# A change to a kernel

A Trainium2 kernel in raw Bass. Each change is traced through the code before it is run; then its result is given, and at the end why.

## The inputs

The reference program's inputs, by name, type and shape:

~~~text
L0_attn_x: float32 [4, 1024, 128]
L0_attn_Wq: float32 [128, 128]
L0_attn_bq: float32 [128]
L0_attn_Wk: float32 [128, 128]
L0_attn_bk: float32 [128]
L0_attn_Wv: float32 [128, 128]
L0_attn_bv: float32 [128]
L0_attn_Wo: float32 [128, 128]
L0_attn_bo: float32 [128]
L0_ffn_centroids: float32 [8, 128]
L0_ffn_ln_g: float32 [8, 128]
L0_ffn_ln_b: float32 [8, 128]
L0_ffn_W1: float32 [8, 128, 512]
L0_ffn_b1: float32 [8, 512]
L0_ffn_W2: float32 [8, 512, 128]
L0_ffn_b2: float32 [8, 128]
L1_attn_Wq: float32 [128, 1024]
L1_attn_Wk: float32 [128, 1024]
L1_attn_Wv: float32 [128, 1024]
L1_attn_Wproj: float32 [1024, 128]
L1_attn_q_rms_w: float32 [64]
L1_attn_k_rms_w: float32 [64]
L1_attn_omega: float32 [16]
L1_attn_u: float32 [16, 64]
L1_ffn_w1_w: float32 [512, 128]
L1_ffn_w1_s: float32 [512]
L1_ffn_w2_w: float32 [512, 128]
L1_ffn_w2_s: float32 [512]
L1_ffn_h1_w: float32 [512, 512]
L1_ffn_h1_s: float32 [512]
L1_ffn_h2_w: float32 [512, 512]
L1_ffn_h2_s: float32 [512]
L1_ffn_w3_w: float32 [128, 512]
L1_ffn_w3_s: float32 [128]
~~~

## The kernel

This version passes the check below. Parts that the changes do not touch are left out, as marked.

~~~python
from contextlib import ExitStack
from itertools import chain
import numpy as np
import concourse.bass as bass
from concourse import mybir
from concourse.alu_op_type import AluOpType as ALU
ACT = mybir.ActivationFunctionType
AX = mybir.AxisListType
F32 = mybir.dt.float32
F32R = mybir.dt.float32r
BF16 = mybir.dt.bfloat16
P = 128
BANK = 512
CHUNK = 512
TILES = CHUNK // P
EPS = 1e-5
POS = 64
MAXROW = 68
MASKED = -1e30
class Lane:
    def __init__(self, nc, engine, name, per):
        self.sem, self.engine, self.per, self.base, self.n = nc.alloc_semaphore(name), engine, per, per, 0
        if per:
            engine.sem_inc(self.sem, per)
    def begin(self, it):
        self.base, self.n = it * self.per + self.per, 0
    def did(self, instruction, k=1):
        instruction.then_inc(self.sem, k)
        self.n += k
        return self.n
    def need(self, engine, number):
        if not (isinstance(self.base, int) and self.base + number == 0):
            engine.wait_ge(self.sem, self.base + number)
def settle(*lanes):
    found, said = [x.n for x in lanes], [x.per for x in lanes]
    assert found == said, (found, said)
def interleave(main, side, n_main, n_side):
    given, left = 0.0, 0
    for n, _ in enumerate(main):
        given += n_side / n_main
        while left < given and next(side, "end") != "end":
            left += 1
        if left < given:
            left = given
    for _ in side:
        pass
def barrier(nc):
    nc.all_engine_barrier()
def sbuf(nc, ctx, name, shape, dt=F32):
    return ctx.enter_context(nc.sbuf_tensor(name, shape, dt))
def attention(nc, ps, const, tag, qh, ql, kh, kl, extra, v_of, y_of, groups, heads, seq):
    NB = 4
    W = seq
    IT = seq // P
    HC = seq // BANK
    two = ql is not None and heads == 2
    wide = P // heads
    R = 4 * heads if heads > 2 else 12
    units = [(c, j) for c in range(HC) for j in range((c + 1) * BANK // P)]
    U = len(units) * heads
    assert U % R == 0 and HC == 2 and groups % NB == 0
    RING = 3
    rows = [(t, j0) for t in range(IT) for j0 in range(0, (t + 1) * P, BANK)]
    CH = len(rows) * heads
    assert CH % RING == 0 and U % RING == 0
    n_load = len(qh) + len(kh) + 1 + len(extra) + (len(ql) + len(kl) if two else 0)
    with ExitStack() as ctx:
        QA = [sbuf(nc, ctx, f"{tag}QA{b}", [P, heads, W], F32R) for b in range(NB)]
        KA = [sbuf(nc, ctx, f"{tag}KA{b}", [P, heads, W], F32R) for b in range(NB)]
        QB = [sbuf(nc, ctx, f"{tag}QB{b}", [P, heads, W], F32R) for b in range(NB)] if two else None
        KB = [sbuf(nc, ctx, f"{tag}KB{b}", [P, heads, W], F32R) for b in range(NB)] if two else None
        V = [sbuf(nc, ctx, f"{tag}V{b}", [P, IT, P]) for b in range(NB)]
        prob = sbuf(nc, ctx, f"{tag}prob", [P, R, BANK])
        mx = sbuf(nc, ctx, f"{tag}mx", [P, heads, IT])
        mx2 = sbuf(nc, ctx, f"{tag}mx2", [P, heads, IT // 2])
        negT = sbuf(nc, ctx, f"{tag}negT", [heads * IT, NB, P], F32R)
        den = sbuf(nc, ctx, f"{tag}den", [P, BANK])
        rec = sbuf(nc, ctx, f"{tag}rec", [P, TILES * heads])
        recw = sbuf(nc, ctx, f"{tag}recw", [P, TILES * heads, wide])
        recb = sbuf(nc, ctx, f"{tag}recb", [P, BANK])
        oT = sbuf(nc, ctx, f"{tag}oT", [P, HC, BANK])
        S1 = [ps[:, n, :] for n in range(RING)]
        S2 = [ps[:, RING + n, :] for n in range(RING)]
        O = ps[:, 6, :]
        D = ps[:, 7, :]
        ld = [nc.alloc_semaphore(f"{tag}_loaded{b}") for b in range(NB)]
        s1_full = nc.alloc_semaphore(f"{tag}_s1_full")
        s1_free = nc.alloc_semaphore(f"{tag}_s1_free")
        mx_done = nc.alloc_semaphore(f"{tag}_mx_done")
        t_full = nc.alloc_semaphore(f"{tag}_t_full")
        neg_full = nc.alloc_semaphore(f"{tag}_neg_full")
        row_full = [nc.alloc_semaphore(f"{tag}_row_full{b}") for b in range(NB)]
        s2_full = nc.alloc_semaphore(f"{tag}_s2_full")
        p_full = nc.alloc_semaphore(f"{tag}_p_full")
        p_free = nc.alloc_semaphore(f"{tag}_p_free")
        d_copied = nc.alloc_semaphore(f"{tag}_d_copied")
        d_turned = nc.alloc_semaphore(f"{tag}_d_turned")
        r_full = nc.alloc_semaphore(f"{tag}_r_full")
        rb_full = nc.alloc_semaphore(f"{tag}_rb_full")
        rb_copied = nc.alloc_semaphore(f"{tag}_rb_copied")
        o_done = nc.alloc_semaphore(f"{tag}_o_done")
        stored = [nc.alloc_semaphore(f"{tag}_stored{c}") for c in range(HC)]
        setup, zeroed = nc.alloc_semaphore(f"{tag}_setup"), nc.alloc_semaphore(f"{tag}_zeroed")
        nc.vector.sem_inc(s1_free, RING)
        nc.scalar.sem_inc(p_full, RING)
        nc.tensor.sem_inc(p_free, R)
        nc.vector.sem_inc(o_done, 1)
        for c in range(HC):
            nc.vector.sem_inc(stored[c], 16)
        def load(g, b, first=True, second=True):
            parts = []
            if first:
                parts += [(QA, r, s) for r, s in qh] + [(KA, r, s) for r, s in kh]
                if two:
                    parts += [(QB, r, s) for r, s in ql] + [(KB, r, s) for r, s in kl]
            if second:
                parts += [(KA if k else QA, r, s) for k, r, s in extra]
            for buf, (r0, r1), src in parts:
                nc.sync.dma_start(buf[b][r0:r1, :, :].bitcast(F32), src(g)).then_inc(ld[b], 16)
            if first:
                nc.sync.dma_start(V[b][:, :, :], v_of(g)).then_inc(ld[b], 16)
        def loaded(engine, r, b):
            engine.wait_ge(ld[b], (r + 1) * 16 * n_load)
        def maxima(g, r, b, h, t, j0):
            k = h * len(rows) + rows.index((t, j0))
            n = g * CH + k
            if k == 0:
                loaded(nc.tensor, r, b)
                nc.tensor.wait_ge(neg_full, g + 1)
            nc.tensor.wait_ge(s1_free, n + 1)
            j1 = min((t + 1) * P, j0 + BANK)
            s = S1[k % RING]
            diag = j1 == (t + 1) * P
            last = nc.tensor.matmul(s[:, 0:j1 - j0], QA[b][:, h, t * P:(t + 1) * P], KA[b][:, h, j0:j1], start=True, stop=not diag)
            if diag:
                last = nc.tensor.matmul(s[:, t * P - j0:j1 - j0], const["identb"][:, :], const["mask_ij"][:, :],
                                        start=False, stop=True)
            last.then_inc(s1_full, 1)
            nc.vector.wait_ge(s1_full, n + 1)
            to = mx[:, h, t:t + 1] if diag else mx2[:, h, t - IT // 2:t - IT // 2 + 1]
            nc.vector.tensor_reduce(to, s[:, 0:j1 - j0], axis=AX.X, op=ALU.max).then_inc(s1_free, 1)
        def turn_maxima(g, b):
            nc.vector.wait_ge(s1_free, (g + 1) * CH + RING)
            upper = mx[:, :, IT // 2:IT]
            nc.vector.tensor_tensor(upper, upper, mx2[:, :, :], ALU.max).then_inc(mx_done, 1)
            nc.tensor.wait_ge(mx_done, g + 1)
            nc.tensor.transpose(S1[0][0:heads * IT, 0:P], mx[:, :, :].rearrange("p h t -> p (h t)"), const["ident"][:, :]).then_inc(t_full, 1)
            nc.vector.wait_ge(t_full, g + 1)
            nc.vector.tensor_scalar(negT[:, b, :], S1[0][0:heads * IT, 0:P], -1.0, None, ALU.mult).then_inc(neg_full, 1)
            nc.sync.wait_ge(neg_full, g + 2)
            nc.sync.dma_start(QA[b][MAXROW:MAXROW + 1, :, :].bitcast(F32), negT[:, b, :].bitcast(F32)).then_inc(row_full[b], 16)
        def exponentials(g, r, b, u, h):
            c, j = units[u]
            k = u * heads + h
            n = g * U + k
            if k == 0:
                nc.tensor.wait_ge(row_full[b], (r + 1) * 16)
            off = max(0, j * P - c * BANK)
            i0, i1 = c * BANK + off, (c + 1) * BANK
            s = S2[k % RING][:, off:BANK]
            diag = j * P >= c * BANK
            nc.tensor.wait_ge(p_full, n + 1)
            last = nc.tensor.matmul(s, KA[b][:, h, j * P:(j + 1) * P], QA[b][:, h, i0:i1], start=True,
                                    stop=not (two or diag))
            if two:
                last = nc.tensor.matmul(s, KB[b][:, h, j * P:(j + 1) * P], QB[b][:, h, i0:i1], start=False, stop=not diag)
            if diag:
                last = nc.tensor.matmul(S2[k % RING][:, off:off + P], const["identb"][:, :], const["mask_ji"][:, :],
                                        start=False, stop=True)
            last.then_inc(s2_full, 1)
            nc.scalar.wait_ge(s2_full, n + 1)
            nc.scalar.wait_ge(p_free, n + 1)
            nc.scalar.activation(prob[:, k % R, off:BANK], s, ACT.Exp).then_inc(p_full, 1)
        def values(g, b, u):
            c, j = units[u]
            off = max(0, j * P - c * BANK)
            first, final = j == 0, u + 1 == len(units) or units[u + 1][0] != c
            if first:
                nc.tensor.wait_ge(o_done, g * HC + c + 1)
            nc.tensor.wait_ge(p_full, g * U + (u + 1) * heads + RING)
            for h in range(heads):
                k = u * heads + h
                last = nc.tensor.matmul(O[h * wide:(h + 1) * wide, off:BANK], V[b][:, j, h * wide:(h + 1) * wide],
                                        prob[:, k % R, off:BANK], start=first, stop=final)
            if two:
                for m in range(2):
                    for h in range(heads):
                        k = u * heads + h
                        lo, hi = max(off, m * 256), (m + 1) * 256
                        if lo < hi:
                            q = 32 * (h + 2 * m)
                            last = nc.tensor.matmul(D[q:q + 32, lo - m * 256:hi - m * 256], const["ones"][:, 0:32],
                                                    prob[:, k % R, lo:hi], start=first,
                                                    stop=final or (m == 0 and units[u][1] * P - c * BANK == P))
            last.then_inc(p_free, heads)
        def copy_den(g, c):
            done = sum(1 for x in units if x[0] <= c) * heads
            nc.scalar.wait_ge(p_free, g * U + done + R)
            if two:
                nc.scalar.activation(den[:, 0:256], D[:, 0:256], ACT.Copy).then_inc(d_copied, 1)
            else:
                nc.scalar.activation(den[:, :], O, ACT.Copy).then_inc(d_copied, 1)
        def turn_den(g, c):
            nc.tensor.wait_ge(d_copied, g * HC + c + 1)
            for t in range(TILES):
                if two:
                    lhs, rhs = den[:, (t % 2) * P:(t % 2 + 1) * P], const["pick"][:, t // 2 * heads:(t // 2 + 1) * heads]
                else:
                    lhs, rhs = den[:, t * P:(t + 1) * P], const["pick"][:, 0:heads]
                last = nc.tensor.matmul(D[:, t * heads:(t + 1) * heads], lhs, rhs, start=True, stop=True)
            last.then_inc(d_turned, 1)
            nc.vector.wait_ge(d_turned, g * HC + c + 1)
            nc.vector.reciprocal(rec[:, :], D[:, 0:TILES * heads]).then_inc(r_full, 1)
            nc.vector.wait_ge(r_full, (g * HC + c) * 2 + 1)
            nc.vector.tensor_copy(recw[:, :, :], rec[:, :].unsqueeze(2).to_broadcast([P, TILES * heads, wide])).then_inc(r_full, 1)
        def spread(g, c):
            nc.tensor.wait_ge(r_full, (g * HC + c) * 2 + 2)
            for t in range(TILES):
                lhs = recw[:, t * heads:(t + 1) * heads, :].rearrange("p h w -> p (h w)")
                last = nc.tensor.matmul(D[:, t * P:(t + 1) * P], lhs, const["ident"][:, :], start=True, stop=True)
            last.then_inc(rb_full, 1)
            nc.scalar.wait_ge(rb_full, g * HC + c + 1)
            nc.scalar.activation(recb[:, :], D, ACT.Copy).then_inc(rb_copied, 1)
        def normalise(g, c):
            nc.vector.wait_ge(rb_copied, g * HC + c + 1)
            nc.vector.wait_ge(stored[c], (g + 1) * 16)
            nc.vector.tensor_tensor(oT[:, c, :], O, recb[:, :], ALU.mult).then_inc(o_done, 1)
            nc.sync.wait_ge(o_done, g * HC + c + 2)
            nc.sync.dma_start(y_of(g, c), oT[:, c, :]).then_inc(stored[c], 16)
        def step(g, r, b, r2, b2, ahead):
            todo = [(h, t, j0) for h in range(heads) for t, j0 in rows] if ahead else []
            total, given = len(todo), [0]
            weight = [0.0]
            every = len(units) * heads + 10
            def fill(w):
                weight[0] += w
                while todo and given[0] < total * weight[0] / every:
                    maxima(g + 2, r2, b2, *todo.pop(0))
                    given[0] += 1
            def exps(u):
                for h in range(heads):
                    exponentials(g, r, b, u, h)
                    fill(1)
            seam = sum(1 for x in units if x[0] == 0)
            for u in range(len(units)):
                exps(u)
                if u == seam:
                    values(g, b, u - 1)
                    copy_den(g, 0)
                elif u == seam + 1:
                    turn_den(g, 0)
                elif u == seam + 2:
                    spread(g, 0)
                    normalise(g, 0)
                elif u == seam + 3:
                    for x in range(seam, u):
                        values(g, b, x)
                elif u:
                    values(g, b, u - 1)
            fill(1)
            values(g, b, len(units) - 1)
            copy_den(g, 1)
            fill(3)
            turn_den(g, 1)
            fill(3)
            spread(g, 1)
# ... lines 267 to 270 left out
        def load_when_free(g, b):
            nc.sync.wait_ge(p_free, (g - NB + 1) * U + R)
            load(g, b)
        for b in range(NB):
            load(b, b, second=False)
        n = n_zero = 0
        for b in range(NB):
            for buf, pos, engine, copy in ((QA, const["qpos"], nc.vector, nc.vector.tensor_copy), (KA, const["kpos"], nc.gpsimd, nc.scalar.copy)):
                for h in range(heads):
                    copy(buf[b][POS:P, h, :], pos[POS:P, :]).then_inc(setup, 1)
                    n += 1
                if not two:
                    engine.memset(buf[b][32:POS, :, :].bitcast(F32), 0.0).then_inc(setup, 1)
                    n += 1
                    for h in range(0, heads, 2):
                        nc.scalar.dma_start(buf[b][24:32, h:h + 2, :].bitcast(F32), const["zeros"].partition_broadcast(8)).then_inc(zeroed, 16)
                        n_zero += 16
        for engine in (nc.sync, nc.tensor):
# ... lines 289 to 291 left out
        for b in range(NB):
            load(b, b, first=False)
        nc.vector.sem_inc(neg_full, 1)
        for b in range(2):
# ... lines 296 to 311 left out
        barrier(nc)
def layernorm(nc, V, A, x, out, stats, mv, rstd, eps, spare, after):
    V.need(nc.vector, after)
    for t in range(TILES):
# ... lines 316 to 328 left out
    return V.n
def turn(nc, T, A, src, bank, dst, ident):
    for t in range(TILES):
        last = nc.tensor.transpose(bank[:, t * P:(t + 1) * P], src[:, t, :], ident)
    n = T.did(last)
    T.need(nc.scalar, n)
    return A.did(nc.scalar.activation(dst[:, :], bank, ACT.Copy))
def project0(nc, ps, const, ins, scr, tokens, heads):
    scale = float(1.0 / np.sqrt(np.float32(P // heads)))
    PER = {"T": 7, "V": 8, "A": 3}
    with ExitStack() as ctx:
# ... lines 340 to 348 left out
        w_in, x_in, out = (nc.alloc_semaphore(f"p0_{s}") for s in ("w_in", "x_in", "out"))
        T, V, A = Lane(nc, nc.tensor, "p0_T", PER["T"]), Lane(nc, nc.vector, "p0_V", PER["V"]), Lane(nc, nc.scalar, "p0_A", PER["A"])
# ... lines 351 to 393 left out
def middle(nc, ps, const, ins, scr, tokens, experts, hidden, heads, dim):
    PER = {"T": 77, "V": 142, "A": 79}
    KC = 4
    FC = hidden // P
    HD = heads * dim
    PAIRS = HD // P
    with ExitStack() as ctx:
# ... lines 401 to 412 left out
        G = sbuf(nc, ctx, "mG", [P, heads])
        om, om1, slopes = (sbuf(nc, ctx, f"m{n}", [P, heads]) for n in ("om", "om1", "slopes"))
        iota = sbuf(nc, ctx, "miota", [P, TILES, experts])
        eps, spare = sbuf(nc, ctx, "meps", [P, 1]), sbuf(nc, ctx, "mspare", [P, 1])
# ... lines 417 to 435 left out
        sem = lambda n: nc.alloc_semaphore(f"m_{n}")
        w_in, c_in, j_in = sem("w_in"), sem("c_in"), sem("j_in")
# ... lines 438 to 452 left out
        def dve(ins_):
            dv[0] += 1
            ins_.then_inc(s0, 1)
            nc.vector.wait_ge(s0, dv[0])
        def act(ins_):
            ac[0] += 1
            nc.vector.wait_ge(s1, ac[0])
            return ins_
# ... lines 461 to 489 left out
        ident = const["ident"][:, :]
# ... lines 491 to 495 left out
        def tiled(view):
            return view.rearrange("p (t d) -> p t d", d=P)
        def load(c, T, V, A):
            at = bass.ds(c * CHUNK, CHUNK)
            for lane in (T, V, A):
                lane.need(nc.sync, lane.n)
            nc.sync.dma_start(y[:, :, :], scr["y0"][:, at].rearrange("(k p) n -> p k n", p=P)).then_inc(c_in, 16)
            nc.sync.dma_start(x[:, :, :], ins["x"][at, :].rearrange("(t p) d -> p t d", p=P)).then_inc(c_in, 16)
        def before(c, T, V, A):
            V.need(nc.tensor, V.n)
            A.need(nc.tensor, A.n)
            nc.tensor.wait_ge(c_in, c * 32 + 32)
            nc.vector.wait_ge(c_in, c * 32 + 32)
            for t in range(TILES):
                for k in range(KC):
# ... lines 511 to 562 left out
            def scaled(e):
                if e >= 2:
                    T.need(nc.vector, up_at[e - 2])
                xe_at[e] = V.did(nc.vector.tensor_scalar(xe[:, e % 2, :], xnT[:, :], gT[:, e:e + 1], bT[:, e:e + 1], ALU.mult, ALU.add))
# ... lines 567 to 600 left out
        def handover(T, V, A):
            A.need(nc.vector, A.n)
            T.need(nc.vector, T.n)
            V.need(nc.vector, V.n)
            V.did(nc.vector.tensor_copy(acc[:, :, :], accn[:, :, :]))
            V.did(nc.vector.tensor_copy(oh[:, :, :], ohn[:, :, :]))
            V.did(nc.vector.tensor_copy(xnT[:, :], xnTn[:, :]))
        def ending(c, T, V, A):
            nc.vector.wait_ge(out_x, c * 16 + 16)
            n2 = layernorm(nc, V, A, acc, x2, stats, mv, rstd, eps, spare, V.n)
            V.need(nc.sync, n2)
            nc.sync.dma_start(scr["x2"][bass.ds(c * CHUNK, CHUNK), :].rearrange("(t p) d -> p t d", p=P), x2[:, :, :]).then_inc(out_x, 16)
            V.need(nc.tensor, n2)
            A.need(nc.tensor, A.n)
            a = turn(nc, T, A, x2, ps[:, 2, :], xT, ident)
            A.need(nc.tensor, a)
# ... lines 617 to 668 left out
            def transpose(k, half):
                t, kind = items[k]
                if kind == 2:
                    return
                V.need(nc.tensor, out_at[k][1])
                if evac:
                    V.need(nc.tensor, evac[-1])
                else:
                    A.need(nc.tensor, zc)
                for m in range(4):
                    b = half * 4 + m
                    last = nc.tensor.transpose(ps[:, 7, m * P:(m + 1) * P], qk[:, kind, b * P:(b + 1) * P], ident)
                turned[k] = T.did(last)
                if kind == 0 and half == 0:
                    nc.vector.wait_ge(out_qk, c * 64 * TILES + (t + 1) * 64)
                    nc.scalar.wait_ge(out_qk, c * 64 * TILES + (t + 1) * 64)
                T.need(nc.scalar, turned[k])
                wn = (wqn, wkn)[kind]
                view = ps[:, 7, :].rearrange("p (m i) -> p m i", i=P)
                to = slice(half * 4, half * 4 + 4)
                hi = A.did(nc.scalar.activation(high[:, kind, to, :], view, ACT.Copy, scale=wn[:, 0:1]))
                A.need(nc.vector, hi)
                evac.append(V.did(nc.vector.scalar_tensor_tensor(low[:, kind, to, :], view, wn[:, 0:1],
                                                                 high[:, kind, to, :].bitcast(F32), ALU.mult, ALU.subtract)))
                if kind == 1 and half == 1:
                    V.need(nc.sync, evac[-1])
                    for n, name in enumerate(("q1", "k1")):
                        for part, buf in enumerate((high, low)):
                            nc.sync.dma_start(scr[name][part, :, at][:, t * P:(t + 1) * P].rearrange("(k p) i -> p k i", p=P),
                                              buf[:, n, :, :].bitcast(F32)).then_inc(out_qk, 16)
# ... lines 699 to 739 left out
        def step(c, T, V, A, last_post, next_pre):
            if next_pre:
                load(c + 1, T, V, A)
            side = chain(*([after(c - 1, T, V, A)] if last_post else []), *([before(c + 1, T, V, A)] if next_pre else []))
            interleave(moe(T, V, A), side, MOE_YIELDS, (AFTER_YIELDS if last_post else 0) + (BEFORE_YIELDS if next_pre else 0))
            ending(c, T, V, A)
            if next_pre:
                handover(T, V, A)
        MOE_YIELDS, AFTER_YIELDS, BEFORE_YIELDS = 8 * experts, 39, 8
        lanes = lambda tag, t, v, a: (Lane(nc, nc.tensor, f"m{tag}_T", t), Lane(nc, nc.vector, f"m{tag}_V", v), Lane(nc, nc.scalar, f"m{tag}_A", a))
        first = lanes("f", 0, 0, 0)
# ... lines 751 to 756 left out
        T, V, A = lanes("l", PER["T"], PER["V"], PER["A"])
# ... lines 758 to 776 left out
def final(nc, ps, const, ins, scr, result, tokens, hidden, kc):
    PER = {"T": 19, "V": 36, "A": 15}
    FC = hidden // P
    with ExitStack() as ctx:
# ... lines 781 to 785 left out
        eps, spare = sbuf(nc, ctx, "feps", [P, 1]), sbuf(nc, ctx, "fspare", [P, 1])
# ... lines 787 to 791 left out
        w_in, c_in, out, s0 = (nc.alloc_semaphore(f"f_{n}") for n in ("w_in", "c_in", "out", "s0"))
# ... lines 793 to 799 left out
        for e in (nc.tensor, nc.vector, nc.scalar):
            e.wait_ge(w_in, 16 * len(weights))
        nc.sync.sem_inc(out, 16)
        ident = const["ident"][:, :]
        steps = tokens // CHUNK
        def tiled(view):
            return view.rearrange("p (t d) -> p t d", d=P)
        def load(c, T, V, A):
            at = bass.ds(c * CHUNK, CHUNK)
            for lane in (T, V, A):
                lane.need(nc.sync, lane.n)
            nc.sync.dma_start(y[:, :, :], scr["y1"][:, at].rearrange("(k p) n -> p k n", p=P)).then_inc(c_in, 16)
            nc.sync.dma_start(x[:, :, :], scr["x2"][at, :].rearrange("(t p) d -> p t d", p=P)).then_inc(c_in, 16)
        def before(c, T, V, A):
            V.need(nc.tensor, V.n)
            A.need(nc.tensor, A.n)
            nc.tensor.wait_ge(c_in, c * 32 + 32)
            nc.vector.wait_ge(c_in, c * 32 + 32)
            for t in range(TILES):
                for k in range(kc):
# ... lines 820 to 834 left out
            def bank():
                if len(ring) >= 4:
                    lane, n = ring[-4]
                    lane.need(nc.tensor, n)
                return ps[:, len(ring) % 4, :]
# ... lines 840 to 869 left out
        def handover(T, V, A):
            for lane in (A, T, V):
                lane.need(nc.vector, lane.n)
            V.did(nc.vector.tensor_copy(x3l[:, :, :], x3[:, :, :]))
            V.need(nc.vector, V.n)
            V.did(nc.vector.tensor_copy(x3[:, :, :], x3n[:, :, :]))
            V.did(nc.vector.tensor_copy(xT[:, :], xTn[:, :]))
# ... lines 877 to 896 left out
        def step(c, T, V, A, last_post, next_pre):
            if next_pre:
                load(c + 1, T, V, A)
            side = chain(*([after(c - 1, T, V, A)] if last_post else []), *([before(c + 1, T, V, A)] if next_pre else []))
            interleave(network(T, V, A), side, NETWORK_YIELDS, (AFTER_YIELDS if last_post else 0) + (BEFORE_YIELDS if next_pre else 0) + 1)
            handover(T, V, A)
        NETWORK_YIELDS, AFTER_YIELDS, BEFORE_YIELDS = 2 * FC + 4 * FC, 3, 6
# ... lines 904 to 906 left out
        first = lanes("f", 0, 0, 0)
        load(0, *first)
        for _ in before(0, *first):
            pass
        handover(*first)
        step(0, *first, False, True)
        barrier(nc)
        T, V, A = lanes("l", PER["T"], PER["V"], PER["A"])
        with nc.Fori(1, steps - 1) as it:
            for lane in (T, V, A):
                lane.begin(it - 1)
            for e in (nc.sync, nc.tensor, nc.vector, nc.scalar):
                for lane in (T, V, A):
                    if lane.engine is not e:
                        lane.need(e, 0)
            step(it, T, V, A, True, True)
        settle(T, V, A)
        barrier(nc)
        final_lanes = lanes("e", 0, 0, 0)
        step(steps - 1, *final_lanes, True, False)
        for _ in after(steps - 1, *final_lanes):
            pass
        nc.sync.wait_ge(out, 16 * (steps + 1))
def build(nc, ins, result, B, S, upto=5):
# ... lines 931 to 933 left out
    ps = nc.alloc_psum_tensor("ps", [P, 8, BANK], F32)
    def scratch(name, shape):
        return nc.dram_tensor(name, shape, F32, kind="Internal").ap()
    scr = {"q0": scratch("s_q0", [2, P, tokens]), "k0": scratch("s_k0", [2, P, tokens]), "v0": scratch("s_v0", [tokens, 512]),
           "y0": scratch("s_y0", [512, tokens]), "x2": scratch("s_x2", [tokens, P]), "ku": scratch("s_ku", [H1, DIM1]),
           "q1": scratch("s_q1", [2, H1 * DIM1, tokens]), "k1": scratch("s_k1", [2, H1 * DIM1, tokens]),
           "v1": scratch("s_v1", [tokens, H1 * DIM1]), "g1": scratch("s_g1", [4 * H1, tokens]),
           "y1": scratch("s_y1", [H1 * DIM1, tokens]), "zero": scratch("s_zero", [4 * S])}
    with ExitStack() as ctx:
        const = {n: sbuf(nc, ctx, f"c_{n}", s, d) for n, s, d in (
            ("ident", [P, P], F32), ("identb", [P, P], BF16), ("mask_ij", [P, P], BF16), ("mask_ji", [P, P], BF16),
            ("ones", [P, 32], F32), ("pick0", [P, 4], F32), ("pick1", [P, 4], F32))}
        c_in, c_set = nc.alloc_semaphore("c_in"), nc.alloc_semaphore("c_set")
        with ExitStack() as tmp:
            mask, zero = sbuf(nc, tmp, "c_mask", [P, 2, P]), sbuf(nc, tmp, "c_zero", [1, 4 * S])
            for d, s in ((const["ident"][:, :], ins["ident"]), (mask[:, :, :], ins["mask"]), (const["pick0"][:, :], ins["pick0"]),
                         (const["pick1"][:, :], ins["pick1"])):
                nc.sync.dma_start(d, s).then_inc(c_in, 16)
            nc.vector.wait_ge(c_in, 64)
            nc.vector.tensor_copy(const["identb"][:, :], const["ident"][:, :]).then_inc(c_set, 1)
            nc.vector.tensor_copy(const["mask_ij"][:, :], mask[:, 0, :]).then_inc(c_set, 1)
            nc.vector.tensor_copy(const["mask_ji"][:, :], mask[:, 1, :]).then_inc(c_set, 1)
            nc.vector.memset(const["ones"][:, :], 1.0).then_inc(c_set, 1)
            nc.vector.memset(zero[:, :], 0.0).then_inc(c_set, 1)
            nc.sync.wait_ge(c_set, 5)
            nc.sync.dma_start(scr["zero"].rearrange("(a n) -> a n", a=1), zero[:, :]).then_inc(c_in, 16)
            nc.sync.wait_ge(c_in, 80)
            barrier(nc)
        if upto >= 1:
            project0(nc, ps, const, ins, scr, tokens, H0)
        const["zeros"] = scr["zero"].rearrange("(h n) -> h n", n=S)[0:2, :]
        def batch(g, per):
            return g // per, g % per
        def head_rows(src, part, per, heads, dim):
            def of(g):
                b, m = batch(g, per)
                return src[part, bass.ds(m * (heads * dim), heads * dim), bass.ds(b * S, S)].rearrange("(h d) i -> d h i", d=dim)
            return of
        def values_of(src, per):
            def of(g):
                b, m = batch(g, per)
                return src[bass.ds(b * S, S), bass.ds(m * P, P)].rearrange("(t p) n -> p t n", p=P)
            return of
        def out_of(dst, per):
            def of(g, c):
                b, m = batch(g, per)
                return dst[bass.ds(m * P, P), bass.ds(b * S + c * BANK, BANK)]
            return of
        def zeros_for(heads):
            return lambda g: scr["zero"].rearrange("(a h n) -> a h n", a=1, n=S)[:, 0:heads, :]
        if upto >= 2:
            with ExitStack() as pos:
                p_in = nc.alloc_semaphore("a0_p_in")
                const["qpos"], const["kpos"] = sbuf(nc, pos, "c_qpos", [P, S]), sbuf(nc, pos, "c_kpos", [P, S])
                const["pick"] = const["pick0"]
                nc.sync.dma_start(const["qpos"][POS:P, :], ins["qpos"]).then_inc(p_in, 16)
                nc.sync.dma_start(const["kpos"][POS:P, :], ins["kpos0"]).then_inc(p_in, 16)
                nc.vector.wait_ge(p_in, 32)
                nc.scalar.wait_ge(p_in, 32)
                per = H0 // 4
                rows = [head_rows(scr["q0"], part, per, 4, D0) for part in range(2)]
                krows = [head_rows(scr["k0"], part, per, 4, D0) for part in range(2)]
                attention(nc, ps, const, "a0",
                          [((0, 8), rows[0]), ((8, 16), rows[0]), ((16, 24), rows[1])], None,
                          [((0, 8), krows[0]), ((8, 16), krows[1]), ((16, 24), krows[0])], None,
                          [(False, (MAXROW, MAXROW + 1), zeros_for(4))], values_of(scr["v0"], per), out_of(scr["y0"], per), B * per, 4, S)
        if upto >= 3:
            middle(nc, ps, const, ins, scr, tokens, 8, 512, H1, DIM1)
        if upto >= 4:
            with ExitStack() as pos:
                p_in = nc.alloc_semaphore("a1_p_in")
                const["qpos"], const["kpos"] = sbuf(nc, pos, "c_qpos1", [P, S]), sbuf(nc, pos, "c_kpos1", [P, S])
                const["pick"] = const["pick1"]
                nc.sync.dma_start(const["qpos"][POS:P, :], ins["qpos"]).then_inc(p_in, 16)
                nc.sync.dma_start(const["kpos"][POS:P, :], ins["kpos1"]).then_inc(p_in, 16)
                nc.vector.wait_ge(p_in, 32)
                nc.scalar.wait_ge(p_in, 32)
                per = H1 // 2
                q = [head_rows(scr["q1"], part, per, 2, DIM1) for part in range(2)]
                k = [head_rows(scr["k1"], part, per, 2, DIM1) for part in range(2)]
                def slopes_of(g):
                    b, m = batch(g, per)
                    return scr["g1"].rearrange("(a h) n -> a h n", a=4)[:, bass.ds(m * 2, 2), bass.ds(b * S, S)]
                attention(nc, ps, const, "a1", [((0, 64), q[0])], [((0, 64), q[0]), ((64, 128), q[1])],
                          [((0, 64), k[0])], [((0, 64), k[1]), ((64, 128), k[0])],
                          [(True, (POS, POS + 4), slopes_of), (False, (MAXROW, MAXROW + 1), zeros_for(2))],
                          values_of(scr["v1"], per), out_of(scr["y1"], per), B * per, 2, S)
        if upto >= 5:
            final(nc, ps, const, ins, scr, result, tokens, 512, H1 * DIM1 // P)
def layout(a):
    f = np.float32
    x = a["L0_attn_x"]
    B, S, _ = x.shape
    E, _, F = a["L0_ffn_W1"].shape
    C = np.ascontiguousarray
    o = {"x": x.reshape(B * S, P)}
    o["wq0"], o["wk0"] = C(a["L0_attn_Wq"].T), C(a["L0_attn_Wk"].T)
    o["bq0"], o["bk0"] = a["L0_attn_bq"].reshape(P, 1), a["L0_attn_bk"].reshape(P, 1)
    wv = np.zeros((P, 16, 32), f)
    wv[:, :, 0:8] = a["L0_attn_Wv"].T.reshape(P, 16, 8)
    bv = np.zeros((16, 32), f)
    bv[:, 0:8] = a["L0_attn_bv"].reshape(16, 8)
    bv[:, 8] = 1.0
    o["wv0"], o["bv0"] = wv.reshape(P, 512), bv.reshape(512)
    wo = np.zeros((16, 32, P), f)
    wo[:, 0:8] = a["L0_attn_Wo"].T.reshape(16, 8, P)
    o["wo0"] = C(wo.reshape(4, P, P).transpose(1, 0, 2))
# ... lines 1041 to 1048 left out
    o["wproj"] = C(a["L1_attn_Wproj"].reshape(8, P, P).transpose(1, 0, 2))
    o["qn"] = np.concatenate([a["L1_attn_q_rms_w"]] * 2).reshape(P, 1)
    o["kn"] = np.concatenate([a["L1_attn_k_rms_w"]] * 2).reshape(P, 1)
    o["kn_row"], o["u"], o["omega"] = a["L1_attn_k_rms_w"], a["L1_attn_u"], a["L1_attn_omega"]
    o["fw1"], o["fw2"] = C(a["L1_ffn_w1_w"].T), C(a["L1_ffn_w2_w"].T)
    o["fh1"] = C(a["L1_ffn_h1_w"].T.reshape(4, P, 512).transpose(1, 0, 2))
    o["fh2"] = C(a["L1_ffn_h2_w"].T.reshape(4, P, 512).transpose(1, 0, 2))
    o["fw3"] = C(a["L1_ffn_w3_w"].T.reshape(4, P, P).transpose(1, 0, 2))
    o["fs3"] = a["L1_ffn_w3_s"]
    o["fsc"] = C(np.stack([a[f"L1_ffn_{n}_s"].reshape(4, P) for n in ("w1", "w2", "h1", "h2")]).transpose(2, 0, 1))
    o["ident"] = np.eye(P, dtype=f)
    upper = np.triu(np.ones((P, P), f), 1)
    o["mask"] = C(np.stack([upper * f(MASKED), upper.T * f(MASKED)]).transpose(1, 0, 2))
    pos = np.arange(S, dtype=f) - f(S // 2)
    q = np.zeros((P - POS, S), f)
    q[0] = q[1] = -pos
    q[2] = q[3] = 1.0
    k0 = np.zeros((P - POS, S), f)
    k0[0], k0[2], k0[MAXROW - POS] = 1.0, pos, 1.0
    k1 = np.zeros((P - POS, S), f)
    k1[MAXROW - POS] = 1.0
    o["qpos"], o["kpos0"], o["kpos1"] = q, k0, k1
    o["jpos"] = C(np.tile(pos, B).reshape(B * S // CHUNK, TILES, P).transpose(0, 2, 1))
    o["slopes"] = np.array([2.0 ** (-(n + 1) / 2) for n in range(16)], f)
    o["iota"] = np.tile(np.arange(E, dtype=f) - E, (TILES, 1))
    p0, p1 = np.zeros((P, 4), f), np.zeros((P, 4), f)
    for n in range(4):
        p0[32 * n + 8, n] = 1.0
        p1[32 * n, n] = 1.0
    o["pick0"], o["pick1"] = p0, p1
    return o, B, S
def kernel(**inputs):
    import concourse.bacc as bacc
    from concourse.bass_utils import run_bass_kernel_spmd
    arrays, B, S = layout({k: np.asarray(v) for k, v in inputs.items()})
    nc = bacc.Bacc("TRN2", target_bir_lowering=False, num_devices=1)
    given, ins = {}, {}
    for name, a in arrays.items():
        given[f"in_{name}"] = np.ascontiguousarray(a)
        ins[name] = nc.dram_tensor(f"in_{name}", a.shape, mybir.dt.from_np(a.dtype), kind="ExternalInput").ap()
    result = nc.dram_tensor("out_0", (B * S, P), F32, kind="ExternalOutput").ap()
    build(nc, ins, result, B, S)
    r = run_bass_kernel_spmd(nc, [given], core_ids=[0])
    return r.results[0]["out_0"].reshape(B, S, P)
~~~

## The check

Each version is built for the chip and then run in the instruction-level simulator with its race detector on. The run must end, and the outputs must be finite and agree with the reference within bounds. A version can fail by a data race, a semaphore race, a deadlock, NaN or inf, wrong values, a read of memory that it has not written, or a refusal by the build. The simulator fills memory that was never written with NaN and refuses most reads of bytes that still belong to an earlier tile.

## Change 1, to the kernel above

~~~diff
--- before.py
+++ after.py
@@ -17,6 +17,7 @@
 POS = 64
 MAXROW = 68
 MASKED = -1e30
+LOWEST = -3e38
 class Lane:
     def __init__(self, nc, engine, name, per):
         self.sem, self.engine, self.per, self.base, self.n = nc.alloc_semaphore(name), engine, per, per, 0
@@ -74,7 +75,11 @@
         mx = sbuf(nc, ctx, f"{tag}mx", [P, heads, IT])
         mx2 = sbuf(nc, ctx, f"{tag}mx2", [P, heads, IT // 2])
         negT = sbuf(nc, ctx, f"{tag}negT", [heads * IT, NB, P], F32R)
-        den = sbuf(nc, ctx, f"{tag}den", [P, BANK])
+        spare, spare_pool = sbuf(nc, ctx, f"{tag}spare", [P, RING]), sbuf(nc, ctx, f"{tag}sparep", [P, R])
+        if two:
+            sums = sbuf(nc, ctx, f"{tag}sums", [P, HC, heads, BANK])
+        else:
+            den = sbuf(nc, ctx, f"{tag}den", [P, BANK])
         rec = sbuf(nc, ctx, f"{tag}rec", [P, TILES * heads])
         recw = sbuf(nc, ctx, f"{tag}recw", [P, TILES * heads, wide])
         recb = sbuf(nc, ctx, f"{tag}recb", [P, BANK])
@@ -93,6 +98,8 @@
         s2_full = nc.alloc_semaphore(f"{tag}_s2_full")
         p_full = nc.alloc_semaphore(f"{tag}_p_full")
         p_free = nc.alloc_semaphore(f"{tag}_p_free")
+        p_masked = nc.alloc_semaphore(f"{tag}_p_masked")
+        summed = nc.alloc_semaphore(f"{tag}_summed")
         d_copied = nc.alloc_semaphore(f"{tag}_d_copied")
         d_turned = nc.alloc_semaphore(f"{tag}_d_turned")
         r_full = nc.alloc_semaphore(f"{tag}_r_full")
@@ -105,6 +112,11 @@
         nc.scalar.sem_inc(p_full, RING)
         nc.tensor.sem_inc(p_free, R)
         nc.vector.sem_inc(o_done, 1)
+        clear_with = nc.gpsimd.to_reg(0.0)
+        DA = HC if two else 0
+        if two:
+            nc.gpsimd.sem_inc(summed, R)
+            nc.tensor.sem_inc(d_turned, HC)
         for c in range(HC):
             nc.vector.sem_inc(stored[c], 16)
         def load(g, b, first=True, second=True):
@@ -131,14 +143,15 @@
             j1 = min((t + 1) * P, j0 + BANK)
             s = S1[k % RING]
             diag = j1 == (t + 1) * P
-            last = nc.tensor.matmul(s[:, 0:j1 - j0], QA[b][:, h, t * P:(t + 1) * P], KA[b][:, h, j0:j1], start=True, stop=not diag)
+            nc.tensor.matmul(s[:, 0:j1 - j0], QA[b][:, h, t * P:(t + 1) * P], KA[b][:, h, j0:j1], start=True, stop=True).then_inc(s1_full, 1)
+            nc.vector.wait_ge(s1_full, n + 1)
             if diag:
-                last = nc.tensor.matmul(s[:, t * P - j0:j1 - j0], const["identb"][:, :], const["mask_ij"][:, :],
-                                        start=False, stop=True)
-            last.then_inc(s1_full, 1)
-            nc.vector.wait_ge(s1_full, n + 1)
-            to = mx[:, h, t:t + 1] if diag else mx2[:, h, t - IT // 2:t - IT // 2 + 1]
-            nc.vector.tensor_reduce(to, s[:, 0:j1 - j0], axis=AX.X, op=ALU.max).then_inc(s1_free, 1)
+                nc.vector.memset(spare[:, k % RING:k % RING + 1], 0.0)
+                nc.vector.tensor_tensor_reduce(s[:, 0:j1 - j0], s[:, 0:j1 - j0], const["mask_ij"][:, BANK - (j1 - j0):BANK],
+                                               1.0, LOWEST, ALU.add, ALU.max, mx[:, h, t:t + 1]).then_inc(s1_free, 1)
+            else:
+                to = mx2[:, h, t - IT // 2:t - IT // 2 + 1]
+                nc.vector.tensor_reduce(to, s[:, 0:j1 - j0], axis=AX.X, op=ALU.max).then_inc(s1_free, 1)
         def turn_maxima(g, b):
             nc.vector.wait_ge(s1_free, (g + 1) * CH + RING)
             upper = mx[:, :, IT // 2:IT]
@@ -160,56 +173,88 @@
             s = S2[k % RING][:, off:BANK]
             diag = j * P >= c * BANK
             nc.tensor.wait_ge(p_full, n + 1)
-            last = nc.tensor.matmul(s, KA[b][:, h, j * P:(j + 1) * P], QA[b][:, h, i0:i1], start=True,
-                                    stop=not (two or diag))
+            last = nc.tensor.matmul(s, KA[b][:, h, j * P:(j + 1) * P], QA[b][:, h, i0:i1], start=True, stop=not two)
             if two:
-                last = nc.tensor.matmul(s, KB[b][:, h, j * P:(j + 1) * P], QB[b][:, h, i0:i1], start=False, stop=not diag)
-            if diag:
-                last = nc.tensor.matmul(S2[k % RING][:, off:off + P], const["identb"][:, :], const["mask_ji"][:, :],
-                                        start=False, stop=True)
+                last = nc.tensor.matmul(s, KB[b][:, h, j * P:(j + 1) * P], QB[b][:, h, i0:i1], start=False, stop=True)
             last.then_inc(s2_full, 1)
             nc.scalar.wait_ge(s2_full, n + 1)
             nc.scalar.wait_ge(p_free, n + 1)
+            if two:
+                nc.scalar.wait_ge(summed, n + 1)
             nc.scalar.activation(prob[:, k % R, off:BANK], s, ACT.Exp).then_inc(p_full, 1)
+            if not two:
+                clear(g, u, h)
+        def clear(g, u, h):
+            c, j = units[u]
+            k = u * heads + h
+            if j * P < c * BANK:
+                return
+            tile = prob[:, k % R, j * P - c * BANK:(j + 1) * P - c * BANK]
+            if two:
+                nc.vector.wait_ge(p_full, g * U + k + 1 + RING)
+                nc.vector.tensor_tensor(tile, tile, const["mask_ji"][:, :], ALU.min).then_inc(p_masked, 1)
+            else:
+                nc.gpsimd.wait_ge(p_full, g * U + k + 1 + RING)
+                nc.gpsimd.tensor_tensor(spare_pool[:, k % R:k % R + 1], const["ones"][:, :], const["ones"][:, :], ALU.add)
+                nc.gpsimd.affine_select(tile, tile, [[1, P]], ALU.is_ge, clear_with, base=0, channel_multiplier=-1).then_inc(p_masked, 1)
+        def masks_until(g, u):
+            diagonals = [sum(1 for c, j in units[:n] if j * P >= c * BANK) for n in (u + 1, len(units))]
+            return (g * diagonals[1] + diagonals[0]) * heads
+        def add_up(g, u, h):
+            c, j = units[u]
+            k = u * heads + h
+            off = max(0, j * P - c * BANK)
+            pool, total = nc.gpsimd, sums[:, c, h, :]
+            if j == 0:
+                if h == 0:
+                    pool.wait_ge(d_turned, g * HC + c + 1)
+                pool.wait_ge(p_full, g * U + k + 1 + RING)
+                if j * P >= c * BANK:
+                    pool.wait_ge(p_masked, masks_until(g, u) - heads + h + 1)
+                pool.tensor_tensor(total, prob[:, k % R, :], const["zero"][:, :], ALU.add).then_inc(summed, 1)
+                return
+            if j * P >= c * BANK:
+                pool.wait_ge(p_masked, masks_until(g, u) - heads + h + 1)
+            else:
+                pool.wait_ge(p_full, g * U + k + 1 + RING)
+            pool.wait_ge(summed, g * U + k + R - heads + 1)
+            pool.tensor_tensor(total[:, off:BANK], total[:, off:BANK], prob[:, k % R, off:BANK], ALU.add).then_inc(summed, 1)
         def values(g, b, u):
             c, j = units[u]
             off = max(0, j * P - c * BANK)
             first, final = j == 0, u + 1 == len(units) or units[u + 1][0] != c
             if first:
                 nc.tensor.wait_ge(o_done, g * HC + c + 1)
-            nc.tensor.wait_ge(p_full, g * U + (u + 1) * heads + RING)
+            if j * P >= c * BANK:
+                nc.tensor.wait_ge(p_masked, masks_until(g, u))
+            else:
+                nc.tensor.wait_ge(p_full, g * U + (u + 1) * heads + RING)
             for h in range(heads):
                 k = u * heads + h
                 last = nc.tensor.matmul(O[h * wide:(h + 1) * wide, off:BANK], V[b][:, j, h * wide:(h + 1) * wide],
                                         prob[:, k % R, off:BANK], start=first, stop=final)
-            if two:
-                for m in range(2):
-                    for h in range(heads):
-                        k = u * heads + h
-                        lo, hi = max(off, m * 256), (m + 1) * 256
-                        if lo < hi:
-                            q = 32 * (h + 2 * m)
-                            last = nc.tensor.matmul(D[q:q + 32, lo - m * 256:hi - m * 256], const["ones"][:, 0:32],
-                                                    prob[:, k % R, lo:hi], start=first,
-                                                    stop=final or (m == 0 and units[u][1] * P - c * BANK == P))
             last.then_inc(p_free, heads)
         def copy_den(g, c):
+            if two:
+                return
             done = sum(1 for x in units if x[0] <= c) * heads
             nc.scalar.wait_ge(p_free, g * U + done + R)
+            nc.scalar.activation(den[:, :], O, ACT.Copy).then_inc(d_copied, 1)
+        def turn_den(g, c):
             if two:
-                nc.scalar.activation(den[:, 0:256], D[:, 0:256], ACT.Copy).then_inc(d_copied, 1)
+                nc.tensor.wait_ge(summed, g * U + sum(1 for x in units if x[0] <= c) * heads + R)
+                nc.tensor.wait_ge(o_done, g * HC + c + 1)
+                for t in range(TILES):
+                    for h in range(heads):
+                        n = t * heads + h
+                        last = nc.tensor.matmul(D[:, n:n + 1], sums[:, c, h, t * P:(t + 1) * P], const["ones"][:, 0:1], start=True, stop=True)
             else:
-                nc.scalar.activation(den[:, :], O, ACT.Copy).then_inc(d_copied, 1)
-        def turn_den(g, c):
-            nc.tensor.wait_ge(d_copied, g * HC + c + 1)
-            for t in range(TILES):
-                if two:
-                    lhs, rhs = den[:, (t % 2) * P:(t % 2 + 1) * P], const["pick"][:, t // 2 * heads:(t // 2 + 1) * heads]
-                else:
-                    lhs, rhs = den[:, t * P:(t + 1) * P], const["pick"][:, 0:heads]
-                last = nc.tensor.matmul(D[:, t * heads:(t + 1) * heads], lhs, rhs, start=True, stop=True)
+                nc.tensor.wait_ge(d_copied, g * HC + c + 1)
+                for t in range(TILES):
+                    last = nc.tensor.matmul(D[:, t * heads:(t + 1) * heads], den[:, t * P:(t + 1) * P], const["pick"][:, 0:heads],
+                                            start=True, stop=True)
             last.then_inc(d_turned, 1)
-            nc.vector.wait_ge(d_turned, g * HC + c + 1)
+            nc.vector.wait_ge(d_turned, g * HC + c + 1 + DA)
             nc.vector.reciprocal(rec[:, :], D[:, 0:TILES * heads]).then_inc(r_full, 1)
             nc.vector.wait_ge(r_full, (g * HC + c) * 2 + 1)
             nc.vector.tensor_copy(recw[:, :, :], rec[:, :].unsqueeze(2).to_broadcast([P, TILES * heads, wide])).then_inc(r_full, 1)
@@ -237,10 +282,19 @@
                 while todo and given[0] < total * weight[0] / every:
                     maxima(g + 2, r2, b2, *todo.pop(0))
                     given[0] += 1
+            late = []
+            def finish():
+                u, h = late.pop(0)
+                clear(g, u, h)
+                add_up(g, u, h)
             def exps(u):
                 for h in range(heads):
                     exponentials(g, r, b, u, h)
                     fill(1)
+                    if two:
+                        late.append((u, h))
+                        if len(late) > 2:
+                            finish()
             seam = sum(1 for x in units if x[0] == 0)
             for u in range(len(units)):
                 exps(u)
@@ -257,6 +311,8 @@
                         values(g, b, x)
                 elif u:
                     values(g, b, u - 1)
+            while late:
+                finish()
             fill(1)
             values(g, b, len(units) - 1)
             copy_den(g, 1)
@@ -941,20 +997,20 @@
            "y1": scratch("s_y1", [H1 * DIM1, tokens]), "zero": scratch("s_zero", [4 * S])}
     with ExitStack() as ctx:
         const = {n: sbuf(nc, ctx, f"c_{n}", s, d) for n, s, d in (
-            ("ident", [P, P], F32), ("identb", [P, P], BF16), ("mask_ij", [P, P], BF16), ("mask_ji", [P, P], BF16),
-            ("ones", [P, 32], F32), ("pick0", [P, 4], F32), ("pick1", [P, 4], F32))}
+            ("ident", [P, P], F32), ("mask_ij", [P, BANK], BF16), ("mask_ji", [P, P], F32),
+            ("ones", [P, 1], F32), ("zero", [P, BANK], F32), ("pick", [P, 4], F32))}
         c_in, c_set = nc.alloc_semaphore("c_in"), nc.alloc_semaphore("c_set")
         with ExitStack() as tmp:
-            mask, zero = sbuf(nc, tmp, "c_mask", [P, 2, P]), sbuf(nc, tmp, "c_zero", [1, 4 * S])
-            for d, s in ((const["ident"][:, :], ins["ident"]), (mask[:, :, :], ins["mask"]), (const["pick0"][:, :], ins["pick0"]),
-                         (const["pick1"][:, :], ins["pick1"])):
-                nc.sync.dma_start(d, s).then_inc(c_in, 16)
-            nc.vector.wait_ge(c_in, 64)
-            nc.vector.tensor_copy(const["identb"][:, :], const["ident"][:, :]).then_inc(c_set, 1)
-            nc.vector.tensor_copy(const["mask_ij"][:, :], mask[:, 0, :]).then_inc(c_set, 1)
-            nc.vector.tensor_copy(const["mask_ji"][:, :], mask[:, 1, :]).then_inc(c_set, 1)
+            mask, zero = sbuf(nc, tmp, "c_mask", [P, P]), sbuf(nc, tmp, "c_zero0", [1, 4 * S])
+            for d, s in ((const["ident"], ins["ident"]), (mask, ins["mask_ij"]), (const["mask_ji"], ins["mask_ji"]), (const["pick"], ins["pick"])):
+                nc.sync.dma_start(d[:, :], s).then_inc(c_in, 16)
+            nc.vector.memset(const["mask_ij"][:, :], 0.0).then_inc(c_set, 1)
+            nc.vector.memset(const["zero"][:, :], 0.0).then_inc(c_set, 1)
             nc.vector.memset(const["ones"][:, :], 1.0).then_inc(c_set, 1)
             nc.vector.memset(zero[:, :], 0.0).then_inc(c_set, 1)
+            nc.vector.wait_ge(c_in, 64)
+            nc.vector.wait_ge(c_set, 1)
+            nc.vector.tensor_copy(const["mask_ij"][:, BANK - P:BANK], mask[:, :]).then_inc(c_set, 1)
             nc.sync.wait_ge(c_set, 5)
             nc.sync.dma_start(scr["zero"].rearrange("(a n) -> a n", a=1), zero[:, :]).then_inc(c_in, 16)
             nc.sync.wait_ge(c_in, 80)
@@ -985,7 +1041,6 @@
             with ExitStack() as pos:
                 p_in = nc.alloc_semaphore("a0_p_in")
                 const["qpos"], const["kpos"] = sbuf(nc, pos, "c_qpos", [P, S]), sbuf(nc, pos, "c_kpos", [P, S])
-                const["pick"] = const["pick0"]
                 nc.sync.dma_start(const["qpos"][POS:P, :], ins["qpos"]).then_inc(p_in, 16)
                 nc.sync.dma_start(const["kpos"][POS:P, :], ins["kpos0"]).then_inc(p_in, 16)
                 nc.vector.wait_ge(p_in, 32)
@@ -1003,7 +1058,6 @@
             with ExitStack() as pos:
                 p_in = nc.alloc_semaphore("a1_p_in")
                 const["qpos"], const["kpos"] = sbuf(nc, pos, "c_qpos1", [P, S]), sbuf(nc, pos, "c_kpos1", [P, S])
-                const["pick"] = const["pick1"]
                 nc.sync.dma_start(const["qpos"][POS:P, :], ins["qpos"]).then_inc(p_in, 16)
                 nc.sync.dma_start(const["kpos"][POS:P, :], ins["kpos1"]).then_inc(p_in, 16)
                 nc.vector.wait_ge(p_in, 32)
@@ -1058,7 +1112,8 @@
     o["fsc"] = C(np.stack([a[f"L1_ffn_{n}_s"].reshape(4, P) for n in ("w1", "w2", "h1", "h2")]).transpose(2, 0, 1))
     o["ident"] = np.eye(P, dtype=f)
     upper = np.triu(np.ones((P, P), f), 1)
-    o["mask"] = C(np.stack([upper * f(MASKED), upper.T * f(MASKED)]).transpose(1, 0, 2))
+    o["mask_ij"] = upper * f(MASKED)
+    o["mask_ji"] = (f(1) - upper.T) * np.finfo(f).max
     pos = np.arange(S, dtype=f) - f(S // 2)
     q = np.zeros((P - POS, S), f)
     q[0] = q[1] = -pos
@@ -1071,11 +1126,9 @@
     o["jpos"] = C(np.tile(pos, B).reshape(B * S // CHUNK, TILES, P).transpose(0, 2, 1))
     o["slopes"] = np.array([2.0 ** (-(n + 1) / 2) for n in range(16)], f)
     o["iota"] = np.tile(np.arange(E, dtype=f) - E, (TILES, 1))
-    p0, p1 = np.zeros((P, 4), f), np.zeros((P, 4), f)
+    o["pick"] = np.zeros((P, 4), f)
     for n in range(4):
-        p0[32 * n + 8, n] = 1.0
-        p1[32 * n, n] = 1.0
-    o["pick0"], o["pick1"] = p0, p1
+        o["pick"][32 * n + 8, n] = 1.0
     return o, B, S
 def kernel(**inputs):
     import concourse.bacc as bacc
~~~

### Trace

1. The diff in order.
 - `LOWEST`. `spare`, `spare_pool` added; `sums` [P,2,2,512] replaces `den` when `two`.
 - New semaphores `p_masked`, `summed`; `summed` preset to R, `d_turned` to HC when `two`.
 - `maxima`: the mask matmul goes; a VectorE `tensor_tensor_reduce` in place on S1 with `mask_ij`.
 - `exponentials`: the mask matmul goes; masking follows Exp in `clear`.
 - `add_up` sums `prob` on GpSimd; `values` drops the ones-matmuls and may wait `p_masked`.
 - `copy_den`/`turn_den`: `two` reduces `sums` against `ones`.
 - `step`: the list `late`. Constants and `layout`: masks reshaped, one `pick`, `zero`, `ones` [P,1].

2. Shapes. HC is 2, so seq is 1024, IT 8, and there are 4+8 = 12 units. a0: heads 4, R 16, U 48. a1: heads 2, R 12, U 24. U%R is 0 in both. rows is 4+8 = 12, so CH is 48 and 24.

3. `maxima`. For t=0, j0=0 the width is 128 and the slice is 384:512, the triangular part. For t=3 the width is 512: 384 zeros, then the triangle on columns 384–511, where the diagonal lies. For t=5, j0=512, the width is 256 and the slice 256:512. For t=5, j0=0 the plain reduce writes `mx2[:, h, 1]`. In each diagonal case the last 128 columns align. S1 is the only PSUM input, the output is fp32, and the mask is in SBUF, so the engine rules hold. The next matmul in that bank waits `s1_free`, incremented by the rewriting instruction. `turn_maxima` waits (g+1)*CH+RING, all reductions included.

4. Can the bare `memset(spare[...])` collide with its own earlier write? The same column returns after at least RING items; `s1_full` n+1 follows a matmul that waited `s1_free` n+1, hence item n-RING, which VectorE ran after its memset. Closed. In `spare_pool` the column returns after R tiles, behind `p_masked`, `values`, `p_free` and `p_full`. Closed.

5. Mask constants. c_set: the first increment comes from `memset(const["mask_ij"])`, and ScalarE/VectorE/GpSimdE queues are strict FIFO, so `wait_ge(c_set, 1)` covers that memset. The copy also waits `c_in` 64 for all four DMAs. Four memsets and one copy make 5, which sync waits for before the barrier. Every byte of `zero`, `ones`, `mask_ij`, `mask_ji`, `pick` is thus written. Omitted parts might name the old constants; those lines are not printed.

6. `clear`, a0. The tile holds j on partitions and i on columns. `affine_select` keeps where i - p >= 0, that is i >= j: causal. GpSimd waits p_full g*48+k+1+3, the matching Exp. `prob` is SBUF, legal for GpSimd. `values` on a diagonal unit waits `masks_until`: u=0 gives 4, u=3 gives 16, u=8 (c=1, j=4) gives 20, u=11 gives 32; group 1 starts at 32. Each equals the number of increments issued. Non-diagonal units keep p_full.

7. `clear`, a1. `mask_ji` is 0 where i<j, else FLT_MAX; min passes a kept positive value and zeroes the others. VectorE waits p_full g*24+k+1+3. Both inputs start at partition 0, so the two-input quadrant hazard is absent.

8. Does Exp on unmasked scores break anything? In a0, `q[0] = -pos`, `k0[0] = 1`, `q[2] = 1`, `k0[2] = pos` give j - i. For i=0, j=127 that adds 127, and fp32 exp overflows near 88.7, so +inf can enter `prob` transiently. The maximum row covers only the causal keys, so nothing bounds those entries. Who reads it before masking? In a0 only `affine_select`, a selection rather than a product: 0 results. In a1 min(inf, 0) = 0. `values` and `add_up` both wait `p_masked` on diagonal units. Arithmetic is therefore finite after masking. The Trainium skill's ScalarE page gives special results only for special inputs and does not say how a finite overflow is flagged. A check that stops on an intermediate inf remains a risk, not settled by the code.

9. `add_up` counts. u=0, h=0, g=0: d_turned >= 1 (preset 2), p_full >= 4, p_masked >= 2-2+0+1 = 1; the sum writes all 512 columns through `zero`, so no unwritten byte is read. u=1, h=1: k=3, p_masked >= 4, summed >= 0+3+12-2+1 = 14, which is k=1 finished (12+2). u=4 (c=1, j=0): not diagonal, d_turned >= 2, fresh `sums[:, 1]`. u=11, h=1: k=23, summed >= 34, that is item 21. Off-diagonal columns below `off` are excluded by `off:BANK`. The next group's u=0 waits d_turned >= 3, that is preset 2 plus `turn_den(0,0)`. `sums` reuse is ordered.

10. `prob` reuse in a1: ACT waits `p_free` n+1 and `summed` n+1. With n=12, summed >= 13 means item 0 was added. Both readers are covered; the masking write precedes them.

11. Does `late` make a cycle? After `exps(u)` two items remain, both of unit u; unit u-1 has its clear and add issued before `values(u-1)`. Before the last `values`, `while late: finish()` empties the list. At seam+1, `turn_den(g,0)` waits summed g*24+8+12, whose adds were issued during `exps(4)`. ACT at seam+3 (u=7) needs items of u=1, already released. `turn_den(g,1)` waits o_done g*2+2, met by `normalise(g,0)` issued earlier. No cycle appears.

12. `turn_den`, two: out D[:, n:n+1] with n = t*2+h, matching `rec` and the `recw` slices. The ACT copy of D from the previous `spread` is before `normalise`, whose `o_done` TensorE waits for; that replaces the removed `d_copied` wait. VectorE's reciprocal waits +DA, matching the preset. `normalise` reads O after `rb_copied`, which follows `rb_full`; matmuls complete in program order, so `values` is finished.

13. Space, KiB per partition. a0: Q/K 128, V 16, prob 32, negT 2, den 2, recw 2, recb 2, oT 4, positions 8, constants about 4: 200 and some bytes. a1: 128+16+24+2+8+2+2+4+8+4 = 198. Below about 208.

14. Weighing. No certain fault found. The riskiest access is the unmasked Exp tile, closed by `p_masked` waits in `values` and `add_up`; residual doubt lies in a transient inf and in the operand order of `tensor_tensor_reduce` and `affine_select`. The forecast is a pass, with inf on the way as the nearest alternative.

Verdict before the run: it passes the check (chance of passing: 66 in 100).

### Result

The version produced NaN or inf.

~~~text
NonfiniteError: dt.float32@ps_set+1536:[[4096, 128], [1, 512]]_acted has 774 nonfinite elements, 1.1810302734375%
~~~

## Trying a fix

Step 8 found it. Offset 1536 is bank 3, `S2[0]`; 512 columns fit a0's first Exp. j - i of at least 89 counts 780 pairs, near 774. The repair must bound diagonal scores before Exp in both attentions, since a1 shares that line; `clear` still masks.

~~~diff
--- before.py
+++ after.py
@@ -19,4 +19,5 @@
 MASKED = -1e30
 LOWEST = -3e38
+CEILING = 60.0
 class Lane:
     def __init__(self, nc, engine, name, per):
@@ -99,4 +100,5 @@
         p_full = nc.alloc_semaphore(f"{tag}_p_full")
         p_free = nc.alloc_semaphore(f"{tag}_p_free")
+        s2_capped = nc.alloc_semaphore(f"{tag}_s2_capped")
         p_masked = nc.alloc_semaphore(f"{tag}_p_masked")
         summed = nc.alloc_semaphore(f"{tag}_summed")
@@ -178,4 +180,8 @@
                 last = nc.tensor.matmul(s, KB[b][:, h, j * P:(j + 1) * P], QB[b][:, h, i0:i1], start=False, stop=True)
             last.then_inc(s2_full, 1)
+            if diag:
+                nc.vector.wait_ge(s2_full, n + 1)
+                nc.vector.tensor_scalar(s[:, 0:P], s[:, 0:P], CEILING, None, ALU.min).then_inc(s2_capped, 1)
+                nc.scalar.wait_ge(s2_capped, masks_until(g, u) - heads + h + 1)
             nc.scalar.wait_ge(s2_full, n + 1)
             nc.scalar.wait_ge(p_free, n + 1)
~~~

The cap touches only the diagonal 128 columns, where exp(60) is finite; causal scores lie near or below zero and stay unchanged. ScalarE waits for exactly that cap, and the next matmul in the bank waits for Exp through `p_full`. Every new wait has its increment issued earlier, so no cycle arises. The risks are one more semaphore per attention and a fault in later, unreached parts such as a1's sums. A pass is likelier than not. Chance of passing: 75 in 100.

The patched version passed the check.

The run confirms that the cap ends the nonfinite Exp and that nothing hidden behind it fails the check; no chip ran it. The patch removes the nonfinite Exp result that the check reports. The masked entries are set to 0 after Exp with or without the cap, so it likely quiets the check and leaves what `values` and `add_up` read as it was. It gives up the direct path from TensorE to ScalarE on diagonal units: Exp there waits for VectorE, and the 128 columns are handled twice, capped and then cleared. The `s2_full` wait kept there adds nothing. That a1 needed the cap is not proven.

## Why change 1 failed

The rule comes from the message: the simulator refuses a nonfinite activation result, even if a later instruction masks it. Before the change the `const["mask_ji"]` matmul added about -1e30 to those S2 entries ahead of Exp.

On a chip `affine_select` replaces those entries in a0 before `values` waits `p_masked`, so likely only the checker objects.

The trace in hindsight. Step 8 went wrong in its weighing, not in its arithmetic. It found the overflow and then rested on "Arithmetic is therefore finite after masking". It kept "A check that stops on an intermediate inf" only as a risk, although the check lists NaN or inf among its failures without limiting them to the outputs. Step 14 named inf as the nearest alternative and still forecast a pass.

The printed position rows made the overflow near certain in the very first unit of a0. The patched version leaves the masking after Exp as it was and bounds the scores ahead of it, which shows that the place of the mask was not itself the fault: the missing bound was.

Step 8 also cites the ScalarE page's special results for special inputs. The Trainium skill's page on ScalarE activation tables adds that a finite input at or above the function's high threshold is evaluated with a high saturation cubic, apart from the special inputs. The counts in steps 6, 9 and 11 recount correctly.

To carry over. When a causal mask moves from before Exp to after it, work out the largest unmasked score that Exp can meet, position rows included. If it passes about 88.7 in fp32, this check fails at the activation itself, whatever masks the result later; a cap ahead of Exp, below that limit and above every score that is kept, is enough.
